# A change to a kernel

A Trainium2 kernel in raw Bass. Each change is traced through the code before it is run; then its result is given, and at the end why.

## The inputs

From the reference program:

~~~python
kernel_name = 'mk_cond_resid_d4_seqx_r4_1ca3c1'
~~~

The reference program's inputs, by name, type and shape:

~~~text
x: float32 [32, 64, 1024]
itok_B_0_15: int32 [32]
itok_B_2_6: int32 [32]
itok_B_78_3631: int32 [32]
itok_B_0_31: int32 [32]
L0_cond_weights: float32 [16, 64, 64]
L1_cond_W_gate: float32 [2752, 1024]
L1_cond_W_up: float32 [2752, 1024]
L1_cond_W_down: float32 [1024, 2752]
L1_cond_A_gate: float32 [1, 16, 16, 1024]
L1_cond_B_gate: float32 [1, 16, 2752, 16]
L1_cond_A_up: float32 [1, 16, 16, 1024]
L1_cond_B_up: float32 [1, 16, 2752, 16]
L1_cond_A_down: float32 [1, 16, 16, 2752]
L1_cond_B_down: float32 [1, 16, 1024, 16]
L2_cond_log_dt: float32 [64]
L2_cond_C: float32 [64, 64, 2]
L2_cond_log_A_real: float32 [64, 64]
L2_cond_A_imag: float32 [64, 64]
L2_cond_D: float32 [64]
L3_cond_weights: float32 [32, 64, 64]
L3_cond_biases: float32 [32, 1, 64]
~~~

## The kernel

This version passes the check below. Parts that the changes do not touch are left out, as marked.

~~~python
from contextlib import ExitStack
import concourse.bass as bass
import numpy as np
from concourse import mybir
ALU = mybir.AluOpType
ACT = mybir.ActivationFunctionType
F32 = mybir.dt.float32
F32R = mybir.dt.float32r
I32 = mybir.dt.int32
P = 128
B, C, T = 32, 64, 1024
F, RANK = 2752, 16
NCOND, NLORA, NSUBJ = 16, 16, 32
NST = 64
NCH = 4
CB = B // NCH
TOK = CB * C
KB = T // P
PAIRS = B // 2
CP = CB // 2
FULL = F // P
# ... lines 22 to 39 stand in the diff
def build(nc, x, cond, lora, length, subj, w0, wgu, wd, agu, ad, bgu, bd, log_dt, c_ri, log_ar, a_im,
          d_skip, w3, bias, out):
    ctx = ExitStack()
    with ctx:
        def sem(name):
            return ctx.enter_context(nc.semaphore(name))
        def dram(name, shape):
# ... lines 47 to 54 stand in the diff
        def place(at, items):
            tiles = []
            for name, shape, dt in items:
                tiles.append(nc.alloc_sbuf_tensor_at(name, shape, dt, offset=at))
# ... lines 59 to 77 stand in the diff
        (ex_x, ex_k, ex_r, ex_p, ex_t, ex_i), at = place(at, [
            (n, [P, 2, C], I32 if n == "ex_i" else F32) for n in "ex_x ex_k ex_r ex_p ex_t ex_i".split()])
        s |= {"dt_": ex_x[:, 0, :], "ea": ex_x[:, 1, :]}
        (jj, ph, drow, last, dexp, vv, ve, uu, ue, ux, rr, ksb, kzero), _ = place(at, [
            ("jj", [P, LS], F32), ("ph", [P, 1], F32), ("drow", [1, C], F32),
            ("last", [1, LS], F32), ("dexp", [1, C, LS], F32),
# ... lines 84 to 93 stand in the diff
        par_in = sem("par_in")
        consts = sem("consts")
        w0_in = sem("w0_in")
        w0_ready = sem("w0_ready")
# ... lines 98 to 103 stand in the diff
        l0_lo = sem("l0_lo")
        raw_in = [sem(f"raw_in{i}") for i in range(2)]
        hi_done = [sem(f"hi_done{i}") for i in range(2)]
        lo_done = [sem(f"lo_done{i}") for i in range(2)]
        unit_done = [sem(f"unit_done{i}") for i in range(2)]
        t_step = sem("t_step")
        t_ready = sem("t_ready")
        silu_done = sem("silu_done")
        mul_done = sem("mul_done")
        act_hi_done = sem("act_hi_done")
        act_done = sem("act_done")
# ... lines 115 to 121 stand in the diff
        x1_in = sem("x1_in")
        toep_in = [sem(f"toep_in{i}") for i in range(TRING)]
        ug_ready = sem("ug_ready")
# ... lines 125 to 133 left out
        CREDIT_CONV, CREDIT_Y, CREDIT_X1 = TRING, 2, 2
# ... lines 135 to 137 left out
        xr = x.rearrange("(c q p) t -> c p q t", c=NCH, q=CP)
        outr = out.rearrange("(n p) t -> n p t", p=P)
        def split_views(u):
# ... lines 141 to 157 stand in the diff
                for q in range(CP):
                    if not (isinstance(c, int) and c == 0):
                        sp.wait_ge(l0_done, (c - 1) * CP + q + 1)
                    sp.dma_start(xn[:, q, :], xr[c, :, q, :]).then_inc(x_in[q], 16)
            def load_unit(c, u, parts):
                i = u % 2
                sp.wait_ge(lo_done[i], nth(c, u))
                for dst, src in parts:
                    sp.dma_start(dst, src).then_inc(raw_in[i], 16)
# ... lines 167 to 173 stand in the diff
                                      agu_of[c, :, u * n + g * n // 2:u * n + (g + 1) * n // 2])
                                     for g in range(2)])
                with sp.Fori(0, FULL) as f:
# ... lines 177 to 187 stand in the diff
                    dst = flat(u % 2, 0, CB * w).rearrange("p (b w) -> p b w", w=w)
                    load_unit(c, u, [(dst[:, b:b + CB // 2, :],
                                      ad_of[c, :, b:b + CB // 2, k0 * RANK:k1 * RANK])
# ... lines 191 to 221 stand in the diff
            for i in range(2):
                sp.wait_ge(out_stored[i], 16 * PAIRS // 2)
        @block.gpsimd
        def _(pool):
            pool.dma_start(ids[0:1, 0, :], cond).then_inc(ids_in, 16)
            pool.dma_start(ids[0:1, 1, :], lora).then_inc(ids_in, 16)
            pool.dma_start(ids[0:1, 2, :], subj).then_inc(ids_in, 16)
            made = [0]
            def const(ins):
                ins.then_inc(consts, 1)
                made[0] += 1
                pool.wait_ge(consts, made[0])
            def select(tile, op, fill, base, pattern, m):
                const(pool.affine_select(out=tile, in_=tile, compare_op=op, fill=fill, base=base,
                                         pattern=pattern, channel_multiplier=m))
# ... lines 237 to 240 left out
            const(pool.memset(last[:, :], 0.0))
            const(pool.memset(last[0:1, LS - 1:LS], 1.0))
            const(pool.memset(dexp[:, :, :], 0.0))
# ... lines 244 to 289 stand in the diff
                    pool.wait_ge(conv_done, g * URING + (j + 1 - URING + CREDIT_CONV))
                    pool.tensor_copy(ug[:, j, :, :].rearrange("p l (c b) -> p l c b", c=NCH),
                                     x1h[:, :, :, :, g * URING + j]).then_inc(ug_ready, 1)
        @block.scalar
        def _(act):
            def load(dst, src):
                act.dma_start(dst, src).then_inc(par_in, 16)
# ... lines 297 to 299 left out
            for g in range(2):
                rows = slice(64 * g, 64 * g + 64)
# ... lines 302 to 321 left out
            act.dma_start(k_dram[:, T:KROW], kzero[:, :]).then_inc(k_stored, 16)
            act.dma_start(k_dram[:, 0:T].rearrange("h (a j) -> a h j", j=LS), ksb[:, :, :]).then_inc(k_stored, 16)
            def hi(c, u):
                i = u % 2
# ... lines 326 to 335 stand in the diff
                for q in range(CP):
                    act.wait_ge(l0_done, c * CP + q + 1)
                    b = L0B + 2 * (q % 2)
                    act.activation(xhi[:, :, q * P:(q + 1) * P],
                                   ps[:, b:b + 2, :].rearrange("p b (k m) -> p (b k) m", m=P),
                                   ACT.Copy).then_inc(l0_hi, 1)
                with act.Fori(0, FULL) as f:
# ... lines 343 to 349 stand in the diff
                    act.activation(silu[:, :], ps[:, GATE, :], ACT.Silu).then_inc(silu_done, 1)
                u = 2 + GU - 1
                hi(c, u)
                hi(c, u + 1)
                act.wait_ge(unit_done[0], nth(c, u) + 1)
                act.wait_ge(mul_done, c * FB + FULL + 1)
                act.activation(silu[0:REST, :], ps[0:REST, GATE, :], ACT.Silu).then_inc(silu_done, 1)
# ... lines 357 to 362 stand in the diff
                hi(c, U_DOWN + 1)
                with act.Fori(0, KB // 2 - 1) as h:
                    for par in range(2):
                        for i in range(2):
# ... lines 367 to 379 stand in the diff
                    act.wait_ge(conv_done, g * TRING + (j + 1))
                    act.activation(toep[:, j, :], rtoep[:, j, ::-1], ACT.Copy).then_inc(toep_ready, 1)
            for n in range(PAIRS):
# ... lines 383 to 386 left out
                act.activation(x2n[:, n % 2, :], ps[:, b:b + 2, :].rearrange("p a t -> p (a t)"),
                               ACT.Copy).then_inc(x2n_ready, 1)
        @block.tensor
        def _(pe):
            def products(bank, w, nblk, r_hi, r_lo, start, stop, first=0):
                for k in range(first, first + nblk):
                    for n, (wt, r) in enumerate(((whi, r_hi), (whi, r_lo), (wlo, r_hi))):
                        ins = pe.matmul(bank, wt[:, w, k, :], r(k), start=start and k == first and n == 0,
                                        stop=stop and k == first + nblk - 1 and n == 2)
                return ins
            pe.wait_ge(kg, KG_UV)
            per_bank = 512 // LS
            for h in range(C):
# ... lines 400 to 403 left out
                ins = pe.matmul(ps[0:LS, h // per_bank, hb * LS:(hb + 1) * LS], uu[:, h, :], vv[:, h, :],
                                start=False, stop=hb == per_bank - 1)
            ins.then_inc(kg, 1)
            pe.wait_ge(w0_ready, 1)
            with pe.Fori(0, NCH) as c:
                pe.wait_ge(x1_ready, c * KB + CREDIT_X1)
                for q in range(CP):
                    pe.wait_ge(x_in[q], c * 16 + 16)
                    if q >= 2:
                        pe.wait_ge(l0_lo, c * CP + q - 1)
                    b = L0B + 2 * (q % 2)
# ... lines 415 to 421 stand in the diff
                    pe.wait_ge(l0_lo, c * CP + 2 * u + 2)
                    pe.wait_ge(lo_done[u], nth(c, u) + 1)
                    t0 = u * TOK // 2
                    products(ps[:, DOWN + u, 0:TOK // 2], u, KB, lambda k: xhi[:, k, t0:t0 + TOK // 2],
                             lambda k: xlo[:, k, t0:t0 + TOK // 2], True, True).then_inc(unit_done[u], 1)
                def x_hi(k):
# ... lines 428 to 436 stand in the diff
                    pe.wait_ge(lo_done[0], nth(c, 2) + f + 1)
                    products(ps[:, GATE, :], 0, KB, x_hi, x_lo, True, False)
                    pe.wait_ge(t_ready, c * 5 + 5)
                    lora_b(ps[:, GATE, :], 0, KB, 0).then_inc(unit_done[0], 1)
                    pe.wait_ge(mul_done, c * FB + f + 1)
                    pe.wait_ge(lo_done[1], nth(c, 2) + f + 1)
                    products(ps[:, UP, :], 1, KB, x_hi, x_lo, True, False)
                    lora_b(ps[:, UP, :], 1, KB, 1).then_inc(unit_done[1], 1)
                u = 2 + GU - 1
# ... lines 446 to 477 stand in the diff
                    pe.wait_ge(toep_ready, h + (1 + TRING))
                    pe.wait_ge(ug_ready, h + 1)
                    pe.wait_ge(y_done, h + (1 + CREDIT_Y - 2))
                    y = ps[:, j % 2, 0:KB * B]
                    u = ug[:, j % URING, :, :].rearrange("p l b -> p (l b)")
                    for d in range(KB):
                        ins = pe.matmul(y[:, d * B:], toep[:, j, d * P:(d + 1) * P], u[:, 0:(KB - d) * B],
                                        start=d == 0, stop=d == KB - 1)
                    ins.then_inc(conv_done, 1)
            pe.wait_ge(x2_done, C + CREDIT_Y)
            pe.wait_ge(w3_ready, 1)
            def turn(n):
                if n >= 2:
                    pe.wait_ge(x2n_ready, n - 1)
                for k in range(KB):
                    ins = pe.transpose(ps[:, 2 * (n % 2) + k // 4, (k % 4) * P:(k % 4) * P + P],
                                       x1s[:, n // CP, k, (n % CP) * P:(n % CP) * P + P], ident[:, :])
                ins.then_inc(turned, 1)
            turn(0)
            for n in range(PAIRS):
                if n + 1 < PAIRS:
                    turn(n + 1)
                pe.wait_ge(x2n_ready, n + 1)
# ... lines 501 to 507 stand in the diff
        def _(dve):
            for i in range(2):
                dve.sem_inc(lo_done[i], 1)
                dve.sem_inc(unit_done[i], 1)
                dve.sem_inc(x1_stored[i], 16)
            dve.sem_inc(silu_done, 1)
            dve.sem_inc(mul_done, 1)
            dve.sem_inc(act_done, 1)
            dve.sem_inc(t_ready, 1)
            dve.sem_inc(x2_done, CREDIT_Y)
            dve.sem_inc(x1_ready, CREDIT_X1)
            dve.sem_inc(conv_done, CREDIT_CONV)
            dve.sem_inc(toep_ready, TRING)
            dve.sem_inc(y_done, CREDIT_Y)
            step = [0]
            def did(ins):
                ins.then_inc(kg, 1)
# ... lines 525 to 643 left out
            after()
            did(tt(uu[:, :, :], uu[:, :, :], ux[:, :, :], ALU.add))
# ... lines 646 to 707 stand in the diff
                    dve.wait_ge(l0_hi, c * CP + q + 1)
                    b = L0B + 2 * (q % 2)
                    sl = slice(q * P, (q + 1) * P)
# ... lines 711 to 730 stand in the diff
                            gate_up(c, f - 1, full, ps[:, UP, :])
                u = 2 + GU - 1
                lo(c, u)
                dve.wait_ge(unit_done[1], nth(c, u - 1) + 1)
                gate_up(c, FULL - 1, full, ps[:, UP, :])
                lo(c, u + 1)
                lo(c, u + 2)
                gate_up(c, FULL, slice(0, REST), ps[REST:P, GATE, :])
# ... lines 739 to 768 stand in the diff
                    h = g * 2 + j
                    dve.wait_ge(conv_done, h + (1 + CREDIT_CONV))
# ... lines 771 to 775 left out
                    tt(xh, xh, yv[:, j, :, :].rearrange("p l (c b) -> p l c b", c=NCH),
                       ALU.add).then_inc(x2_done, 1)
            for n in range(PAIRS):
# ... lines 779 to 781 left out
                ts(ostage[:, n % 2, :], ps[:, 4 + 2 * (n % 2):6 + 2 * (n % 2), :].rearrange("p a t -> p (a t)"),
                   bcol[:, n:n + 1], None, ALU.add).then_inc(out_ready, 1)
def blocks(a, n):
    return a.reshape(n, P, -1).transpose(1, 0, 2)
def kernel(x, itok_B_0_15, itok_B_2_6, itok_B_78_3631, itok_B_0_31, L0_cond_weights, L1_cond_W_gate,
# ... lines 787 to 792 left out
    cut = FULL * P
# ... lines 794 to 798 left out
    wgu = w.reshape(KB, P, GU, P).transpose(2, 1, 0, 3)
    bg = n(L1_cond_B_gate)[0].transpose(0, 2, 1).reshape(NLORA * RANK, F)
# ... lines 801 to 815 stand in the diff
        "w0": n(L0_cond_weights), "wgu": wgu, "wd": wd, "agu": agu, "ad": ad, "bgu": bgu, "bd": bd,
        "log_dt": n(L2_cond_log_dt), "c_ri": n(L2_cond_C).transpose(2, 1, 0), "log_ar": n(L2_cond_log_A_real).T,
# ... lines 818 to 828 left out
~~~

## The check

Each version is built for the chip and then run in the instruction-level simulator with its race detector on. The run must end, and the outputs must be finite and agree with the reference within bounds. A version can fail by a data race, a semaphore race, a deadlock, NaN or inf, wrong values, a read of memory that it has not written, or a refusal by the build. The simulator fills memory that was never written with NaN and refuses most reads of bytes that still belong to an earlier tile.

## Change 1, to the kernel above

~~~diff
--- before.py
+++ after.py
@@ -22,18 +22,20 @@
 REST = F - FULL * P
 FB = FULL + 1
 GU = 2 * FULL + 1
-HALF = FB // 2
+D0 = 12
+HB = CB // 2
+HT = TOK // 2
 AD_UNITS = ((0, 8), (8, 15), (15, 22))
 UNITS = 2 + GU + len(AD_UNITS) + 2 * KB
 U_DOWN = 2 + GU + len(AD_UNITS)
 US = UNITS // 2
-assert REST * 2 == P and UNITS % 2 == 0 and U_DOWN % 2 == 0 and TOK == 512
+assert REST * 2 == P and HB * RANK * 2 == P and UNITS % 2 == 0 and U_DOWN % 2 == 0 and TOK == 512
 LS = 32
 KROW = T + P
 TRING, URING = 4, 4
 ROUND = 1.5 * 2.0 ** 23
 LN2_HI, LN2_LO = 0.693359375, -2.12194440e-4
-CONSTS_KERNEL, CONSTS = 6, 19
+CONSTS_KERNEL, CONSTS = 6, 16
 KG_TH, KG_EXP, KG_SIN = 17, 24, 42
 KG_UV = 83
 TWO_PI = 6.283185
@@ -47,8 +49,8 @@
             return nc.dram_tensor(name, shape, F32).ap()
         agu_of = dram("agu_of_batches", (NCH, P, CB * 2 * KB * RANK))
         ad_of = dram("ad_of_batches", (NCH, P, CB, FB * RANK))
-        bgu_of = dram("bgu_of_batches", (NCH, P, (GU + 1) * P))
-        bd_of = dram("bd_of_batches", (NCH, P, T))
+        bgu_of = dram("bgu_of_batches", (NCH, P, GU + 1, 2, P))
+        bd_of = dram("bd_of_batches", (NCH, P, KB, 2, P))
         x1_dram = dram("x1_dram", (NCH, P, KB, TOK))
         k_dram = dram("k_dram", (C, KROW))
         base = (nc.sbuf_base + 63) // 64 * 64
@@ -59,19 +61,25 @@
                 at += (int(np.prod(shape[1:])) * 4 + 63) // 64 * 64
             assert at <= nc.sbuf_usable_end, (at, nc.sbuf_usable_end)
             return tiles, at
-        (ids, ident, w0bd, mask4, mask8, len_i, len_f), at = place(base, [
-            ("ids", [1, 4, B], I32), ("ident", [P, P], F32), ("w0bd", [P, PAIRS, P], F32),
-            ("mask4", [P, CB // 2], F32), ("mask8", [P, CB], F32),
-            ("len_i", [P, B], I32), ("len_f", [P, B], F32)])
+        (ids, ident, wbd, mask4, len_i, len_f, mask, bcol, ug), at = place(base, [
+            ("ids", [1, 4, B], I32), ("ident", [P, P], F32), ("wbd", [P, PAIRS, P], F32),
+            ("mask4", [P, HB], F32),
+            ("len_i", [P, B], I32), ("len_f", [P, B], F32),
+            ("mask", [P, KB, B], F32), ("bcol", [P, PAIRS], F32), ("ug", [P, URING, KB, B], F32)])
         stage_base = at
-        (xn, xhi, xlo, raw, whi, wlo, t_hi, t_lo, t32, silu, act32, x1out), at = place(stage_base, [
-            ("xn", [P, CP, T], F32), ("xhi", [P, KB, TOK], F32R), ("xlo", [P, KB, TOK], F32R),
+        (xn,), at = place(stage_base, [("xn", [P, CP, T], F32)])
+        (t32, silu, act32, x1out, spare), at = place(at, [
+            ("t32", [P, TOK], F32), ("silu", [P, TOK], F32), ("act32", [P, TOK], F32),
+            ("x1out", [P, 2, TOK], F32), ("spare", [P, KB - 5, TOK], F32)])
+        (xlo, xhi), raw_base = place(at, [("xlo", [P, KB, TOK], F32R), ("xhi", [P, KB, TOK], F32R)])
+        (x1s,), end = place(stage_base, [("x1s", [P, NCH, KB, TOK], F32)])
+        assert end == raw_base
+        (raw, whi, wlo, t_hl), at = place(raw_base, [
             ("raw", [P, 2, 12, P], F32), ("whi", [P, 2, 12, P], F32R), ("wlo", [P, 2, 12, P], F32R),
-            ("t_hi", [P, 2, TOK], F32R), ("t_lo", [P, 2, TOK], F32R), ("t32", [P, TOK], F32),
-            ("silu", [P, TOK], F32), ("act32", [P, TOK], F32), ("x1out", [P, 2, TOK], F32)])
+            ("t_hl", [P, 2, 2, HT], F32R)])
         act_base = at
         (act_hi, act_lo), at = place(act_base, [
-            ("act_hi", [P, FB, TOK], F32R), ("act_lo", [P, FB, TOK], F32R)])
+            ("act_hi", [P, FB, TOK], F32R), ("act_lo", [P, FULL, TOK], F32R)])
         small = "aim cre cim adt w1 w2 adt32 wc tmp th s1 c1 sh em er ei n2 qr qi cr ci al be".split()
         sm, at = place(act_base, [("s4_" + n, [P, C], F32) for n in small])
         s = dict(zip(small, sm))
@@ -84,10 +92,10 @@
             ("vv", [P, C, LS], F32), ("ve", [P, C, LS], F32), ("uu", [P, C, LS], F32),
             ("ue", [P, C, LS], F32), ("ux", [P, C, LS], F32), ("rr", [P, C, LS], F32),
             ("ksb", [LS, C, LS], F32), ("kzero", [C, P], F32)])
-        (rtoep, toep, mask, yv, ug, bcol, w3bd, x2n, ostage, x1s), _ = place(stage_base, [
-            ("rtoep", [P, TRING, T], F32), ("toep", [P, TRING, T], F32), ("mask", [P, KB, B], F32), ("yv", [P, 2, KB, B], F32),
-            ("ug", [P, URING, KB, B], F32), ("bcol", [P, PAIRS], F32), ("w3bd", [P, PAIRS, P], F32),
-            ("x2n", [P, 2, T], F32), ("ostage", [P, 2, T], F32), ("x1s", [P, NCH, KB, TOK], F32)])
+        (rtoep, toep, yv, x2n, ostage), _ = place(raw_base, [
+            ("rtoep", [P, TRING, T], F32), ("toep", [P, TRING, T], F32), ("yv", [P, 2, KB, B], F32),
+            ("x2n", [P, 2, T], F32), ("ostage", [P, 2, T], F32)])
+        RAW_TILES = 2 * 12 * P // T
         ps = ctx.enter_context(nc.psum_tensor("ps", [P, 8, 512], F32))
         GATE, UP, DOWN, TDB, L0B = 0, 1, 2, 6, 4
         ids_in = sem("ids_in")
@@ -98,6 +106,7 @@
         gathered = sem("gathered")
         kg = sem("kernel_step")
         k_stored = sem("k_stored")
+        silu_table = sem("silu_table")
         x_in = [sem(f"x_in{q}") for q in range(CP)]
         l0_done = sem("l0_done")
         l0_hi = sem("l0_hi")
@@ -115,7 +124,6 @@
         res_step = sem("res_step")
         x1_ready = sem("x1_ready")
         x1_stored = [sem(f"x1_stored{i}") for i in range(2)]
-        conv_init = sem("conv_init")
         mask_ready = sem("mask_ready")
         w3_in = sem("w3_in")
         w3_ready = sem("w3_ready")
@@ -141,17 +149,18 @@
             i = u % 2
             if u < 2:
                 r = raw[:, i, 0:KB, :].rearrange("p a b -> p (a b)").rearrange(
-                    "p (b g k r) -> p g b k r", b=CB // 2, g=2, r=RANK)
-                return [(r[:, g], lambda t, g=g: t[:, i, 0:KB, :].rearrange(
-                    "p k (g b r) -> p g b k r", g=2, r=RANK)[:, g]) for g in range(2)]
+                    "p (b g k r) -> p g b k r", b=HB, g=2, r=RANK)
+                v = [t[:, i, 0:KB, :].rearrange("p k (g b r) -> p g b k r", g=2, r=RANK) for t in (whi, wlo)]
+                return [(r[:, g], v[0][:, g], v[1][:, g]) for g in range(2)]
             if U_DOWN > u >= 2 + GU:
                 k0, k1 = AD_UNITS[u - 2 - GU]
                 n = k1 - k0
                 r = raw[:, i, 0:n, :].rearrange("p a b -> p (a b)").rearrange(
-                    "p (b k r) -> p b k r", b=CB, r=RANK)
-                return [(r, lambda t: t[:, i, 0:n, :].rearrange("p k (b r) -> p b k r", r=RANK))]
-            n = KB + 2 if u == 1 + GU else KB + 1 if u < U_DOWN else HALF + u % 2
-            return [(raw[:, i, 0:n, :], lambda t: t[:, i, 0:n, :])]
+                    "p (f b k r) -> p f b k r", f=2, b=HB, r=RANK)
+                v = [t[:, i, 0:n, :].rearrange("p k (s b r) -> p s b k r", s=2, r=RANK) for t in (whi, wlo)]
+                return [(r[:, f], v[f][:, 0], v[f][:, 1]) for f in range(2)]
+            n = KB + 4 if u == 1 + GU else KB + 2 if u < U_DOWN else D0
+            return [(raw[:, i, 0:n, :], whi[:, i, 0:n, :], wlo[:, i, 0:n, :])]
         @block.sync
         def _(sp):
             def load_x(c):
@@ -167,7 +176,7 @@
             def flat(i, a, b):
                 return raw[:, i, :, :].rearrange("p a b -> p (a b)")[:, a:b]
             def chunk(c, last):
-                sp.wait_ge(gathered, (c * CB + CB) * 16 * 4)
+                sp.wait_ge(gathered, (c * CB + CB) * 16 * 6)
                 n = CB // 2 * 2 * KB * RANK
                 for u in range(2):
                     load_unit(c, u, [(flat(u, g * n // 2, (g + 1) * n // 2),
@@ -177,11 +186,12 @@
                     for g in range(2):
                         sp.wait_ge(lo_done[g], nth(c, 2) + f)
                         sp.dma_start(raw[:, g, 0:KB, :], wgu[2 * f + g]).then_inc(raw_in[g], 16)
-                        sp.dma_start(raw[:, g, KB, :],
-                                     bgu_of[c, :, bass.ds((2 * f + g) * P, P)]).then_inc(raw_in[g], 16)
+                        sp.dma_start(raw[:, g, KB:KB + 2, :], bgu_of[c, :, bass.ds(2 * f + g, 1)].rearrange(
+                            "p o f m -> p (o f) m")).then_inc(raw_in[g], 16)
                 u = 2 + GU - 1
                 load_unit(c, u, [(raw[:, 0, 0:KB, :], wgu[GU - 1]),
-                                 (flat(0, KB * P, (KB + 2) * P), bgu_of[c, :, (GU - 1) * P:(GU + 1) * P])])
+                                 (raw[:, 0, KB:KB + 4, :],
+                                  bgu_of[c, :, GU - 1:GU + 1].rearrange("p o f m -> p (o f) m"))])
                 for n, (k0, k1) in enumerate(AD_UNITS):
                     u = 2 + GU + n
                     w = (k1 - k0) * RANK
@@ -191,31 +201,58 @@
                                      for b in (0, CB // 2)])
                 if not last:
                     load_x(c + 1)
-                with sp.Fori(0, KB) as lb:
+                else:
+                    sp.wait_ge(l0_done, NCH * CP)
+                    for i in range(2):
+                        sp.wait_ge(x1_stored[i], 16 + 16 * (NCH - 1) * KB // 2)
+                    sp.dma_start(x1s[:, 0, :, :], x1_dram[0]).then_inc(x1_in, 16)
+                def load_down(lb):
                     for i in range(2):
                         sp.wait_ge(lo_done[i], nth(c, U_DOWN) + lb)
                         if i == 0:
-                            sp.dma_start(raw[:, 0, 0:6, :], wd[lb, 0, :, 0:6, :]).then_inc(raw_in[0], 16)
-                            sp.dma_start(raw[:, 0, 6:HALF, :], wd[lb, 0, :, 6:HALF, :]).then_inc(raw_in[0], 16)
+                            for k in (0, D0 // 2):
+                                sp.dma_start(raw[:, 0, k:k + D0 // 2, :],
+                                             wd[lb, :, k:k + D0 // 2, :]).then_inc(raw_in[0], 16)
                         else:
-                            sp.dma_start(raw[:, 1, 0:HALF, :], wd[lb, 1]).then_inc(raw_in[1], 16)
-                            sp.dma_start(raw[:, 1, HALF, :],
-                                         bd_of[c, :, bass.ds(lb * P, P)]).then_inc(raw_in[1], 16)
+                            sp.dma_start(raw[:, 1, 0:FB - D0, :], wd[lb, :, D0:FB, :]).then_inc(raw_in[1], 16)
+                            sp.dma_start(raw[:, 1, FB - D0:D0, :], bd_of[c, :, bass.ds(lb, 1)].rearrange(
+                                "p o f m -> p (o f) m")).then_inc(raw_in[1], 16)
+                if not last:
+                    with sp.Fori(0, KB) as lb:
+                        load_down(lb)
+                    return
+                for lb in range(2):
+                    load_down(lb)
+                sp.wait_ge(t_ready, 1 + NCH * 5)
+                sp.wait_ge(act_done, 1 + NCH * FB)
+                sp.dma_start(x1s[:, 1, :, :], x1_dram[1]).then_inc(x1_in, 16)
+                with sp.Fori(2, KB) as lb:
+                    load_down(lb)
             load_x(0)
             with sp.Fori(0, NCH - 1) as c:
                 chunk(c, False)
             chunk(NCH - 1, True)
-            sp.wait_ge(unit_done[1], NCH * US + 1)
+            def load_x1(k0, k1):
+                sp.wait_ge(x1_ready, CREDIT_X1 + (NCH - 1) * KB + k1)
+                sp.dma_start(x1s[:, 2, k0:k1, :], x1_dram[2, :, k0:k1, :]).then_inc(x1_in, 16)
+            kt = bass.AP(k_dram.tensor, 0, [[KROW, C], [1, P], [1, T]])
+            def load_toep(h, j):
+                sp.dma_start(rtoep[:, j, :], kt[h]).then_inc(toep_in[j], 16)
+            load_x1(0, KB - 2)
+            load_x1(KB - 2, KB - 1)
+            sp.wait_ge(k_stored, 32)
             for i in range(2):
-                sp.wait_ge(x1_stored[i], 16 + 16 * NCH * KB // 2)
-            for c in range(NCH):
-                sp.dma_start(x1s[:, c, :, :], x1_dram[c]).then_inc(x1_in, 16)
-            sp.wait_ge(k_stored, 32)
-            kt = bass.AP(k_dram.tensor, 0, [[KROW, C], [1, P], [1, T]])
-            with sp.Fori(0, C // TRING) as g:
+                sp.wait_ge(lo_done[i], 1 + NCH * US)
+            for j in range(RAW_TILES):
+                load_toep(j, j)
+            load_x1(KB - 1, KB)
+            sp.wait_ge(unit_done[1], 1 + NCH * US)
+            for j in range(RAW_TILES, TRING):
+                load_toep(j, j)
+            with sp.Fori(1, C // TRING) as g:
                 for j in range(TRING):
                     sp.wait_ge(toep_ready, g * TRING + (j + 1))
-                    sp.dma_start(rtoep[:, j, :], kt[g * TRING + j]).then_inc(toep_in[j], 16)
+                    load_toep(g * TRING + j, j)
             for n in range(PAIRS):
                 sp.wait_ge(out_ready, n + 1)
                 sp.dma_start(outr[n], ostage[:, n % 2, :]).then_inc(out_stored[n % 2], 16)
@@ -244,46 +281,49 @@
             assert made[0] == CONSTS_KERNEL
             const(pool.memset(ident[:, :], 0.0))
             select(ident[:, :], ALU.not_equal, 1.0, 0, [[-1, P]], 1)
-            halves = [(mask4[64 * g:64 * g + 64, :], CB // 2) for g in range(2)]
-            for m, n in [(mask8[:, :], CB)] + halves:
+            for m in (mask4[0:64, :], mask4[64:P, :]):
                 const(pool.memset(m, 0.5))
-                select(m, ALU.is_ge, 0.0, 0, [[-RANK, n]], 1)
-                select(m, ALU.is_ge, 0.0, RANK - 1, [[RANK, n]], -1)
+                select(m, ALU.is_ge, 0.0, 0, [[-RANK, HB]], 1)
+                select(m, ALU.is_ge, 0.0, RANK - 1, [[RANK, HB]], -1)
             const(pool.memset(kzero[:, :], 0.0))
-            const(pool.memset(w0bd[:, :, :], 0.0))
+            const(pool.memset(wbd[:, :, :], 0.0))
             assert made[0] == CONSTS
             pool.wait_ge(ids_in, 48)
-            w0v = w0bd[:, :, :].rearrange("p n (g d) -> p n g d", g=2)
+            wv = wbd[:, :, :].rearrange("p n (g d) -> p n g d", g=2)
             with pool.Fori(0, PAIRS) as n:
                 for g in range(2):
                     k = pool.value_load(ids[0:1, 0, bass.ds(2 * n + g, 1)], min_val=0, max_val=NCOND - 1)
-                    pool.dma_start(w0v[64 * g:64 * g + 64, bass.ds(n, 1), g, :],
+                    pool.dma_start(wv[64 * g:64 * g + 64, bass.ds(n, 1), g, :],
                                    w0[bass.ds(k, 1)].rearrange("o c d -> c o d")).then_inc(w0_in, 16)
             with pool.Fori(0, NCH) as c:
-                with pool.Fori(0, CB) as b:
-                    k = pool.value_load(ids[0:1, 1, bass.ds(c * CB + b, 1)], min_val=0, max_val=NLORA - 1)
-                    wa = 2 * KB * RANK
-                    pool.dma_start(agu_of[c, :, bass.ds(b * wa, wa)], agu[k]).then_inc(gathered, 16)
-                    pool.dma_start(bgu_of[c, bass.ds(b * RANK, RANK), :], bgu[k]).then_inc(gathered, 16)
-                    pool.dma_start(ad_of[c, :, b, :], ad[k]).then_inc(gathered, 16)
-                    pool.dma_start(bd_of[c, bass.ds(b * RANK, RANK), :], bd[k]).then_inc(gathered, 16)
-                pool.wait_ge(gathered, (c * CB + CB) * 16 * 4)
-            pool.wait_ge(unit_done[1], NCH * US + 1)
-            for i in range(2):
-                pool.wait_ge(x1_stored[i], 16 + 16 * NCH * KB // 2)
-            pool.memset(w3bd[:, :, :], 0.0).then_inc(conv_init, 1)
+                for half in range(2):
+                    with pool.Fori(0, HB) as b:
+                        k = pool.value_load(ids[0:1, 1, bass.ds(c * CB + b + half * HB, 1)], min_val=0,
+                                            max_val=NLORA - 1)
+                        wa = 2 * KB * RANK
+                        pool.dma_start(agu_of[c, :, bass.ds((b + half * HB) * wa, wa)],
+                                       agu[k]).then_inc(gathered, 16)
+                        pool.dma_start(ad_of[c, :, b + half * HB, :], ad[k]).then_inc(gathered, 16)
+                        for twice in range(2):
+                            rows = bass.ds(b * RANK + twice * HB * RANK, RANK)
+                            pool.dma_start(bgu_of[c, rows, :, half, :], bgu[k]).then_inc(gathered, 16)
+                            pool.dma_start(bd_of[c, rows, :, half, :], bd[k]).then_inc(gathered, 16)
+                pool.wait_ge(gathered, (c * CB + CB) * 16 * 6)
             pool.iota(mask[:, :, :], pattern=[[P, KB], [0, B]], base=0, channel_multiplier=1,
                       allow_small_or_imprecise_dtypes=True).then_inc(mask_ready, 1)
-            pool.wait_ge(conv_init, 1)
-            w3v = w3bd[:, :, :].rearrange("p n (g d) -> p n g d", g=2)
+            pool.wait_ge(l0_done, NCH * CP)
             with pool.Fori(0, PAIRS) as n:
                 for g in range(2):
                     k = pool.value_load(ids[0:1, 2, bass.ds(2 * n + g, 1)], min_val=0, max_val=NSUBJ - 1)
-                    pool.dma_start(w3v[64 * g:64 * g + 64, bass.ds(n, 1), g, :],
+                    pool.dma_start(wv[64 * g:64 * g + 64, bass.ds(n, 1), g, :],
                                    w3[bass.ds(k, 1)].rearrange("o c d -> c o d")).then_inc(w3_in, 16)
                     pool.dma_start(bcol[64 * g:64 * g + 64, bass.ds(n, 1)],
                                    bias[bass.ds(k, 1), :].rearrange("o d -> d o")).then_inc(w3_in, 16)
-            pool.wait_ge(x1_in, 16 * NCH)
+            pool.wait_ge(w3_in, 2 * 16 * B)
+            pool.tensor_tensor(wbd[:, :, :], wbd[:, :, :], ident[:, :].unsqueeze(1).to_broadcast([P, PAIRS, P]),
+                               ALU.add).then_inc(w3_ready, 1)
+            pool.wait_ge(x1_in, 16 * 5)
+            pool.wait_ge(x1_ready, CREDIT_X1 + NCH * KB)
             x1h = x1s[:, :, :, :].rearrange("p c l (b h) -> p l c b h", h=C)
             with pool.Fori(0, C // URING) as g:
                 for j in range(URING):
@@ -326,10 +366,12 @@
                 n = nth(c, u)
                 act.wait_ge(raw_in[i], n * 32)
                 act.wait_ge(unit_done[i], n)
-                for r, w in split_views(u):
-                    ins = act.activation(w(whi), r, ACT.Copy)
+                for r, w_hi, _ in split_views(u):
+                    ins = act.activation(w_hi, r, ACT.Copy)
                 ins.then_inc(hi_done[i], 1)
-            with act.Fori(0, NCH) as c:
+            act.activation(silu[0:1, 0:1], drow[0:1, 0:1], ACT.Silu).then_inc(silu_table, 1)
+            act.wait_ge(silu_table, 1)
+            def chunk(c, last):
                 hi(c, 0)
                 hi(c, 1)
                 act.wait_ge(x1_ready, c * KB + CREDIT_X1)
@@ -343,7 +385,7 @@
                     for g in range(2):
                         act.wait_ge(raw_in[g], (nth(c, 2) + f) * 32)
                         act.wait_ge(unit_done[g], nth(c, 2) + f)
-                        act.activation(whi[:, g, 0:KB + 1, :], raw[:, g, 0:KB + 1, :],
+                        act.activation(whi[:, g, 0:KB + 2, :], raw[:, g, 0:KB + 2, :],
                                        ACT.Copy).then_inc(hi_done[g], 1)
                     act.wait_ge(unit_done[0], nth(c, 2) + f + 1)
                     act.wait_ge(mul_done, c * FB + f + 1)
@@ -357,6 +399,8 @@
                 hi(c, u + 2)
                 hi(c, u + 3)
                 def store(lb, par):
+                    if last:
+                        return
                     act.wait_ge(x1_ready, c * KB + lb + (1 + CREDIT_X1))
                     act.dma_start(x1_dram[c, :, lb, :], x1out[:, par, :]).then_inc(x1_stored[par], 16)
                 hi(c, U_DOWN)
@@ -367,13 +411,16 @@
                             n = nth(c, U_DOWN) + h * 2 + (par + 1)
                             act.wait_ge(raw_in[i], n * 32)
                             act.wait_ge(unit_done[i], n)
-                            act.activation(whi[:, i, 0:HALF + i, :], raw[:, i, 0:HALF + i, :],
-                                           ACT.Copy).then_inc(hi_done[i], 1)
+                            act.activation(whi[:, i, :, :], raw[:, i, :, :], ACT.Copy).then_inc(hi_done[i], 1)
                         store(h * 2 + par, par)
                 hi(c, UNITS - 2)
                 hi(c, UNITS - 1)
                 store(KB - 2, 0)
                 store(KB - 1, 1)
+            with act.Fori(0, NCH - 1) as c:
+                chunk(c, False)
+            chunk(NCH - 1, True)
+            act.wait_ge(unit_done[1], 1 + NCH * US)
             with act.Fori(0, C // TRING) as g:
                 for j in range(TRING):
                     act.wait_ge(toep_in[j], g * 16 + 16)
@@ -415,7 +462,7 @@
                     for k in range(KB):
                         ins = pe.matmul(ps[:, b + k // 4, (k % 4) * P:(k % 4) * P + P],
                                         xn[:, q, k * P:(k + 1) * P],
-                                        w0bd[:, bass.ds(c * CP + q, 1), :].rearrange("p o d -> p (o d)"),
+                                        wbd[:, bass.ds(c * CP + q, 1), :].rearrange("p o d -> p (o d)"),
                                         start=True, stop=True)
                     ins.then_inc(l0_done, 1)
                 for u in range(2):
@@ -428,9 +475,11 @@
                     return xhi[:, k, :]
                 def x_lo(k):
                     return xlo[:, k, :]
-                def lora_b(bank, w, k, g, cols=slice(0, P)):
-                    for n, (wt, t) in enumerate(((whi, t_hi), (whi, t_lo), (wlo, t_hi))):
-                        ins = pe.matmul(bank, wt[:, w, k, cols], t[:, g, :], start=False, stop=n == 2)
+                def lora_b(bank, w, k, g, stop=True):
+                    for half in range(2):
+                        for n, wt in enumerate((whi, wlo)):
+                            ins = pe.matmul(bank[:, half * HT:half * HT + HT], wt[:, w, k + half, :],
+                                            t_hl[:, g, half, :], start=False, stop=stop and half == 1 and n == 1)
                     return ins
                 with pe.Fori(0, FULL) as f:
                     pe.wait_ge(silu_done, c * FB + f + 1)
@@ -446,32 +495,37 @@
                 pe.wait_ge(silu_done, c * FB + FULL + 1)
                 pe.wait_ge(lo_done[0], nth(c, u) + 1)
                 products(ps[:, GATE, :], 0, KB, x_hi, x_lo, True, False)
-                lora_rest = ((whi, t_hi), (whi, t_lo), (wlo, t_hi))
-                for n, (wt, t) in enumerate(lora_rest):
-                    pe.matmul(ps[:, GATE, :], wt[:, 0, KB, :], t[:, 0, :], start=False, stop=False)
-                for n, (wt, t) in enumerate(lora_rest):
-                    ins = pe.matmul(ps[:, GATE, :], wt[:, 0, KB + 1, :], t[:, 1, :], start=False, stop=n == 2)
-                ins.then_inc(unit_done[0], 1)
+                lora_b(ps[:, GATE, :], 0, KB, 0, stop=False)
+                lora_b(ps[:, GATE, :], 0, KB + 2, 1).then_inc(unit_done[0], 1)
                 for n, (k0, k1) in enumerate(AD_UNITS):
                     u = 2 + GU + n
                     pe.wait_ge(act_done, c * FB + k1 + 1)
                     pe.wait_ge(lo_done[u % 2], nth(c, u) + 1)
-                    products(ps[:, TDB, :], u % 2, k1 - k0, lambda k: act_hi[:, k0 + k, :],
-                             lambda k: act_lo[:, k0 + k, :], n == 0,
-                             n == len(AD_UNITS) - 1).then_inc(unit_done[u % 2], 1)
+                    for k in range(k0, k1):
+                        for half in range(2):
+                            w = (whi, wlo)[half][:, u % 2, k - k0, :]
+                            cols = slice(half * HT, half * HT + HT)
+                            ins = pe.matmul(ps[:, TDB + half, 0:HT], w, act_hi[:, k, cols], start=k == 0,
+                                            stop=k == FULL)
+                            if k < FULL:
+                                ins = pe.matmul(ps[0:P // 2, TDB + half, 0:HT], w[:, 0:P // 2], act_lo[:, k, cols],
+                                                start=False, stop=False)
+                    ins.then_inc(unit_done[u % 2], 1)
                 with pe.Fori(0, KB // 2) as h:
                     for par in range(2):
                         bank = ps[:, DOWN + par, :]
                         n = nth(c, U_DOWN) + h * 2 + par
                         pe.wait_ge(x1_ready, c * KB + h * 2 + (par + CREDIT_X1 - 1))
                         pe.wait_ge(lo_done[0], n + 1)
-                        products(bank, 0, HALF, lambda k: act_hi[:, k, :], lambda k: act_lo[:, k, :],
+                        products(bank, 0, D0, lambda k: act_hi[:, k, :], lambda k: act_lo[:, k, :],
                                  True, False).then_inc(unit_done[0], 1)
                         pe.wait_ge(lo_done[1], n + 1)
-                        products(bank, 1, HALF, lambda k: act_hi[:, HALF + k, :],
-                                 lambda k: act_lo[:, HALF + k, :], False, False)
+                        products(bank, 1, FULL - D0, lambda k: act_hi[:, D0 + k, :],
+                                 lambda k: act_lo[:, D0 + k, :], False, False)
+                        for wt in (whi, wlo):
+                            pe.matmul(bank, wt[:, 1, FULL - D0, :], act_hi[:, FULL, :], start=False, stop=False)
                         pe.wait_ge(t_ready, c * 5 + 6)
-                        lora_b(bank, 1, HALF, 0).then_inc(unit_done[1], 1)
+                        lora_b(bank, 1, FB - D0, 0).then_inc(unit_done[1], 1)
             with pe.Fori(0, C // TRING) as g:
                 for j in range(TRING):
                     h = g * TRING + j
@@ -501,7 +555,7 @@
                 if n >= 2:
                     pe.wait_ge(out_ready, n - 1)
                 for k in range(2):
-                    ins = pe.matmul(ps[:, 4 + 2 * (n % 2) + k, :], w3bd[:, n, :],
+                    ins = pe.matmul(ps[:, 4 + 2 * (n % 2) + k, :], wbd[:, n, :],
                                     x2n[:, n % 2, k * 512:(k + 1) * 512], start=True, stop=True)
                 ins.then_inc(l3_done, 1)
         @block.vector
@@ -646,62 +700,82 @@
             assert step[0] == KG_UV, step
             dve.wait_ge(consts, CONSTS)
             dve.wait_ge(w0_in, 16 * B)
-            tt(w0bd[:, :, :], w0bd[:, :, :], ident[:, :].unsqueeze(1).to_broadcast([P, PAIRS, P]),
+            tt(wbd[:, :, :], wbd[:, :, :], ident[:, :].unsqueeze(1).to_broadcast([P, PAIRS, P]),
                ALU.add).then_inc(w0_ready, 1)
-            dve.memset(t_hi[:, :, :].bitcast(F32), 0.0).then_inc(t_step, 1)
-            dve.memset(t_lo[:, :, :].bitcast(F32), 0.0).then_inc(t_step, 1)
             step[0] += 1
             after()
             did(dve.tensor_copy(ksb[:, :, :].rearrange("p h j -> p (h j)"),
                                 ps[0:LS, 0:4, :].rearrange("p a b -> p (a b)")))
             dve.wait_ge(k_stored, 32)
-            dve.memset(act_hi[REST:P, FB - 1, :].bitcast(F32), 0.0).then_inc(t_step, 1)
-            dve.memset(act_lo[REST:P, FB - 1, :].bitcast(F32), 0.0).then_inc(t_step, 1)
-            dve.wait_ge(t_step, 5)
             def f32(t):
                 return t.bitcast(F32)
             def lo(c, u):
                 i = u % 2
                 dve.wait_ge(hi_done[i], nth(c, u))
-                for r, w in split_views(u):
-                    ins = tt(w(wlo), r, f32(w(whi)), ALU.subtract)
+                for r, w_hi, w_lo in split_views(u):
+                    ins = tt(w_lo, r, f32(w_hi), ALU.subtract)
                 ins.then_inc(lo_done[i], 1)
-            TS0 = 5
+            TS0 = 1
             TSC = 10
-            def lora_t(c, piece, src, rows, cols, g, m, bats):
-                n = TS0 + 2 * piece
-                base_ = c * TSC
-                dve.wait_ge(t_ready, c * 5 + (piece + 1))
-                dst = t32[rows, cols].rearrange("p (b n) -> p b n", b=bats)
-                tt(dst, src.rearrange("p (b n) -> p b n", b=bats),
-                   m.unsqueeze(2).to_broadcast([src.shape[0], bats, C]), ALU.mult).then_inc(t_step, 1)
-                dve.wait_ge(t_step, base_ + n + 1)
-                dve.tensor_copy(t_hi[rows, g, cols], t32[rows, cols]).then_inc(t_step, 1)
-                dve.wait_ge(t_step, base_ + n + 2)
-                tt(t_lo[rows, g, cols], t32[rows, cols], f32(t_hi[rows, g, cols]),
-                   ALU.subtract).then_inc(t_ready, 1)
+            def lora_t_gate_up(c, u):
+                n = c * TSC + TS0 + 3 * u
+                dve.wait_ge(t_ready, c * 5 + 1)
+                cols = slice(u * HT, u * HT + HT)
+                tt(t32[:, cols].rearrange("p (b n) -> p b n", n=C),
+                   ps[:, DOWN + u, 0:HT].rearrange("p (b n) -> p b n", n=C),
+                   mask4[:, :].unsqueeze(2).to_broadcast([P, HB, C]), ALU.mult).then_inc(t_step, 1)
+                dve.wait_ge(t_step, n + 1)
+                for g in range(2):
+                    mine = slice(64 * g, 64 * g + 64)
+                    dve.tensor_copy(t_hl[mine, g, u, :], t32[mine, cols]).then_inc(t_step, 1)
+                for g in range(2):
+                    mine, other = slice(64 * g, 64 * g + 64), slice(64 - 64 * g, P - 64 * g)
+                    dve.wait_ge(t_step, n + 2 + g)
+                    tt(t_hl[other, g, u, :], t32[mine, cols], f32(t_hl[mine, g, u, :]),
+                       ALU.subtract).then_inc(t_ready, 1)
+            def lora_t_down(c):
+                n = c * TSC + TS0 + 6
+                top = t32[0:64, :]
+                halves = top.rearrange("p (f n) -> p f n", n=HT)
+                dve.wait_ge(t_ready, c * 5 + 5)
+                dve.tensor_copy(halves, ps[64:P, TDB:TDB + 2, 0:HT]).then_inc(t_step, 1)
+                dve.wait_ge(t_step, n + 1)
+                tt(halves, halves, ps[0:64, TDB:TDB + 2, 0:HT], ALU.add).then_inc(t_step, 1)
+                dve.wait_ge(t_step, n + 2)
+                by_batch = top.rearrange("p (f b n) -> p f b n", f=2, n=C)
+                tt(by_batch, by_batch, mask4[0:64, :].unsqueeze(1).unsqueeze(3).to_broadcast([64, 2, HB, C]),
+                   ALU.mult).then_inc(t_step, 1)
+                dve.wait_ge(t_step, n + 3)
+                dve.tensor_copy(t_hl[0:64, 0, :, :], halves).then_inc(t_step, 1)
+                dve.wait_ge(t_step, n + 4)
+                tt(t_hl[64:P, 0, :, :], halves, f32(t_hl[0:64, 0, :, :]), ALU.subtract).then_inc(t_ready, 1)
+            full = slice(0, P)
             def gate_up(c, f, rows, up):
                 n = c * FB + f
                 dve.wait_ge(silu_done, n + 2)
                 dve.wait_ge(act_done, n + 1)
                 tt(act32[rows, :], silu[rows, :], up, ALU.mult).then_inc(mul_done, 1)
                 dve.wait_ge(mul_done, n + 2)
-                a_hi = act_hi[rows, bass.ds(f, 1), :].rearrange("p o t -> p (o t)")
-                a_lo = act_lo[rows, bass.ds(f, 1), :].rearrange("p o t -> p (o t)")
+                if rows == full:
+                    a_hi, a_lo = (t[:, bass.ds(f, 1), :].rearrange("p o t -> p (o t)") for t in (act_hi, act_lo))
+                else:
+                    a_hi, a_lo = act_hi[rows, FULL, :], act_hi[REST:P, FULL, :]
                 dve.tensor_copy(a_hi, act32[rows, :]).then_inc(act_hi_done, 1)
                 dve.wait_ge(act_hi_done, n + 1)
                 tt(a_lo, act32[rows, :], f32(a_hi), ALU.subtract).then_inc(act_done, 1)
-            def residual(c, lb, par, free):
+            def residual(c, lb, par, last):
                 dve.wait_ge(unit_done[1], nth(c, U_DOWN + 1) + lb + 1)
-                dve.wait_ge(x1_stored[par], free)
-                o = x1out[:, par, :]
+                if last:
+                    o = x1s[:, NCH - 1, bass.ds(lb, 1), :].rearrange("p o t -> p (o t)")
+                else:
+                    dve.wait_ge(x1_stored[par], c * (KB // 2 * 16) + (lb - par) * 8 + 16)
+                    o = x1out[:, par, :]
                 tt(o, ps[:, DOWN + par, :], f32(xhi[:, bass.ds(lb, 1), :]).rearrange("p o t -> p (o t)"),
                    ALU.add).then_inc(res_step, 1)
                 dve.wait_ge(res_step, c * KB + lb + 1)
                 tt(o, o, f32(xlo[:, bass.ds(lb, 1), :]).rearrange("p o t -> p (o t)"),
                    ALU.add).then_inc(x1_ready, 1)
-            full = slice(0, P)
-            with dve.Fori(0, NCH) as c:
+            def chunk(c, last):
                 lo(c, 0)
                 lo(c, 1)
                 for q in range(CP):
@@ -711,20 +785,14 @@
                     tt(xlo[:, :, sl], ps[:, b:b + 2, :].rearrange("p b (k m) -> p (b k) m", m=P),
                        f32(xhi[:, :, sl]), ALU.subtract).then_inc(l0_lo, 1)
                 lo(c, 2)
-                piece = 0
                 for u in range(2):
                     dve.wait_ge(unit_done[u], nth(c, u) + 1)
-                    for g in range(2):
-                        rows = slice(64 * u, 64 * u + 64)
-                        cols = slice(u * TOK // 2, (u + 1) * TOK // 2)
-                        lora_t(c, piece, ps[64 * g:64 * g + 64, DOWN + u, 0:TOK // 2], rows, cols, g,
-                               mask4[64 * g:64 * g + 64, :], CB // 2)
-                        piece += 1
+                    lora_t_gate_up(c, u)
                 lo(c, 3)
                 with dve.Fori(1, FULL) as f:
                     for g in range(2):
                         dve.wait_ge(hi_done[g], nth(c, 2) + f)
-                        tt(wlo[:, g, 0:KB + 1, :], raw[:, g, 0:KB + 1, :], f32(whi[:, g, 0:KB + 1, :]),
+                        tt(wlo[:, g, 0:KB + 2, :], raw[:, g, 0:KB + 2, :], f32(whi[:, g, 0:KB + 2, :]),
                            ALU.subtract).then_inc(lo_done[g], 1)
                         if g == 0:
                             dve.wait_ge(unit_done[1], nth(c, 2) + f)
@@ -739,30 +807,30 @@
                 lo(c, u + 3)
                 lo(c, U_DOWN)
                 dve.wait_ge(unit_done[1], nth(c, U_DOWN - 1) + 1)
-                lora_t(c, 4, ps[:, TDB, :], full, slice(0, TOK), 0, mask8[:, :], CB)
+                lora_t_down(c)
                 lo(c, U_DOWN + 1)
                 with dve.Fori(0, KB // 2 - 1) as h:
                     for par in range(2):
                         lb = h * 2 + par
                         for i in range(2):
                             dve.wait_ge(hi_done[i], nth(c, U_DOWN) + lb + 1)
-                            tt(wlo[:, i, 0:HALF + i, :], raw[:, i, 0:HALF + i, :],
-                               f32(whi[:, i, 0:HALF + i, :]), ALU.subtract).then_inc(lo_done[i], 1)
+                            tt(wlo[:, i, :, :], raw[:, i, :, :], f32(whi[:, i, :, :]), ALU.subtract).then_inc(lo_done[i], 1)
                             if i == 0:
-                                residual(c, lb, par, (c * (KB // 2) + h) * 16 + 16)
+                                residual(c, lb, par, last)
                 for lb in (KB - 2, KB - 1):
                     if lb == KB - 2:
                         lo(c, U_DOWN + 2 * (KB - 1))
-                    residual(c, lb, lb % 2, (c * (KB // 2) + lb // 2) * 16 + 16)
+                    residual(c, lb, lb % 2, last)
                     if lb == KB - 2:
                         lo(c, U_DOWN + 2 * (KB - 1) + 1)
+            with dve.Fori(0, NCH - 1) as c:
+                chunk(c, False)
             dve.wait_ge(mask_ready, 1)
-            dve.wait_ge(w3_in, 2 * 16 * B)
-            tt(w3bd[:, :, :], w3bd[:, :, :], ident[:, :].unsqueeze(1).to_broadcast([P, PAIRS, P]),
-               ALU.add).then_inc(w3_ready, 1)
             tt(mask[:, :, :], mask[:, :, :], len_f[:, :].unsqueeze(1).to_broadcast([P, KB, B]),
                ALU.is_lt).then_inc(mask_ready, 1)
+            chunk(NCH - 1, True)
             dve.wait_ge(mask_ready, 2)
+            dve.wait_ge(x1_in, 16 * 5)
             x1h = x1s[:, :, :, :].rearrange("p c l (b h) -> p l c b h", h=C)
             with dve.Fori(0, C // 2) as g:
                 for j in range(2):
@@ -801,15 +869,16 @@
     bu = n(L1_cond_B_up)[0].transpose(0, 2, 1).reshape(NLORA * RANK, F)
     zero = np.zeros((NLORA * RANK, REST), np.float32)
     bgu = np.concatenate([gate_up_blocks(bg, bu, 0).reshape(NLORA * RANK, -1), bg[:, cut:], zero, zero,
-                          bu[:, cut:]], 1).reshape(NLORA, RANK, (GU + 1) * P)
+                          bu[:, cut:]], 1).reshape(NLORA, RANK, GU + 1, P)
     a = np.stack([n(L1_cond_A_gate)[0], n(L1_cond_A_up)[0]], 1)
     agu = a.reshape(NLORA, 2, RANK, KB, P).transpose(0, 4, 1, 3, 2).reshape(NLORA, P, -1)
-    pad = FB * P - F
-    ad = np.pad(n(L1_cond_A_down)[0], ((0, 0), (0, 0), (0, pad)))
+    ad = n(L1_cond_A_down)[0]
+    ad = np.concatenate([ad, ad[:, :, cut:]], 2)
     ad = ad.reshape(NLORA, RANK, FB, P).transpose(0, 3, 2, 1).reshape(NLORA, P, -1)
-    wd = np.pad(n(L1_cond_W_down).T, ((0, pad), (0, 0)))
-    wd = wd.reshape(2, HALF, P, KB, P).transpose(3, 0, 2, 1, 4)
-    bd = n(L1_cond_B_down)[0].transpose(0, 2, 1)
+    wd = n(L1_cond_W_down).T
+    wd = np.concatenate([wd, wd[cut:]], 0)
+    wd = wd.reshape(FB, P, KB, P).transpose(2, 1, 0, 3)
+    bd = n(L1_cond_B_down)[0].transpose(0, 2, 1).reshape(NLORA, RANK, KB, P)
     arrays = {
         "x": n(x).reshape(B * C, T), "cond": n(itok_B_0_15).reshape(1, B), "lora": n(itok_B_2_6).reshape(1, B),
         "length": n(itok_B_78_3631), "subj": n(itok_B_0_31).reshape(1, B),
~~~

### Trace

**1. Hunks in order.**
- Constants: HALF goes; D0=12, HB=4, HT=256 arrive; CONSTS 19→16.
- DRAM: `bgu_of` and `bd_of` gain a half axis.
- SBUF: `wbd`, `mask`, `bcol`, `ug` move to the base; `x1s` overlays `xn`…`xhi`; conv tiles overlay `raw`…; `t_hl` replaces `t_hi`/`t_lo`; `act_lo` has FULL blocks.
- Semaphores: `silu_table` in, `conv_init` out.
- `split_views` returns triples; AD units put hi and lo side by side.
- sync: new DMA shapes, early `x1s` loads, `rtoep` prefetch.
- gpsimd: gathers per half, twice; w3 goes into `wbd`; Pool does the ident add.
- scalar: Silu preload, peeled last chunk, wait before conv.
- tensor: new `lora_b`, AD on banks 6 and 7, 12/10 down split.
- vector: new LoRA routines, packed rest block, in-place last residual, mask moved.
- Host: rest rows duplicated.

**2. Sizes.** B=32 gives CB=8, CP=4, PAIRS=16, TOK=512, FULL=21, FB=22, UNITS=2+43+3+16=64, US=32. From `stage_base`: `xn` 16384; `t32`, `silu`, `act32` 6144; `x1out` 4096; `spare` 6144; `xlo` and `xhi` 32768. The sum is 65536, and `x1s` is 4·8·512·4=65536, so `assert end == raw_base` holds. `x1s[0]` is `xn`, `[1]` the middle, `[2]` `xlo`, `[3]` `xhi`.
Base tiles: 512+512+8192+64+128+128+1024+64+4096=14720. Stage 65536, raw group 3·12288+4096=40960, act 45056+43008=88064. Total 209280. The Trainium skill's SBUF page gives about 208 KiB usable, leaving about 3,500; the value of `nc.sbuf_base` is not printed. It likely fits. The visible kernel-phase tiles need 5888+3072+66624=75584 from `act_base`, below 88064.

**3. Constants.** 6, ident 2, two masks of 3, kzero, wbd: 16. `assert made[0] == CONSTS` holds.

**4. Gathers.** Per batch there are agu, ad, two bgu and two bd: 6 DMAs, 768 per chunk, matching `(c * CB + CB) * 16 * 6`. The Pool waits per chunk, so no later chunk can fill the count. Rows b·16 and 64+b·16 cover all 128 for each half, so no row is unwritten.

**5. Raw layout.** Gate/up units hold 8+2 blocks and the rest unit 8+4=12. Down unit 0 takes 12, unit 1 takes 10+2. Each unit has two DMAs, 32 increments, matching `n * 32`. `whi[:, i, :, :]` therefore reads only filled blocks. `wd` padded to 2816 rows reshapes to (8,128,22,128).

**6. AD units.** `v[f][:, 0]` and `v[f][:, 1]` put half f's hi columns at 0–63 and lo at 64–127, in `whi` for f=0 and `wlo` for f=1. ACT now writes `wlo`: does PE still read it? `act.wait_ge(unit_done[i], n)` covers PE's last use, and DVE's earlier write precedes that use through `lo_done`. DVE's lo follows `hi_done`. Closed.

**7. AD matmuls.** start is at k=0 for banks 6 and 7 separately, over all quadrants, so neither clears the other. `act_lo` adds on rows 0–63 only, k≤20, within its 21 blocks. At k=21 `act_hi` holds hi rows 0–63 and lo rows 64–127, with duplicated weights. Does bank 7 clash with L0 at q=1,3? This chunk's PE has waited `l0_lo`; the next waits `x1_ready`, which DVE raises after `lora_t_down`. Closed.

**8. LoRA counts.** Old TS0=5 with four removed memsets implies one hidden increment, hence TS0=1. Chunk 0, u=0: n=1; multiply makes 2, copies make 3 and 4; waits are 2, 3, 4. u=1 starts at n=4. Down starts at 7 and ends at 11, which is next chunk's n. `t_ready` adds 4+1 per chunk: PE waits 5 and 6, DVE 1 and 5. Correct in chunk 3 too: 20 and 21.
`t_hl` for g=0 has hi in the lower half, g=1 the reverse; duplicated B rows make both right. Each slot's 128 rows are written, so dropping the memsets leaves nothing unread-safe. In `lora_t_down`, each instruction has at most one PSUM input, and every two-SBUF-input operation starts both in one quadrant. PE's reads of the old `t_hl` precede the awaited AD `unit_done[1]`.

**9. lora_b.** The opening product with start covers the whole bank; both 256-column halves then accumulate. Rest unit uses blocks 8,9 and 10,11; down uses 10,11. Indices agree.

**10. Early x1s loads.** `x1s[0]` over `xn` waits `l0_done` 16, PE's last read. `x1_stored` at 16+16·12=208 means all three chunks' stores landed. `x1s[1]` waits `t_ready` 21 and `act_done` 1+88=89, after the last reads of `t32`, `silu`, `act32`; `x1out` is released by 208. Can that wait block lb=2 for ever? `lora_t_down` needs only AD units, already loaded. No cycle.
`x1s[2]` pieces wait 32, 33, 34 on `x1_ready`: each `xlo` slice is read by then. `x1_in` totals 5·16=80.

**11. In-place residual.** `x1s[:, 3, lb]` is exactly `xhi[:, lb]`. Is an fp32 `tensor_tensor` with output on its input safe? Addresses coincide element for element, so no shifted overlap. PE's `xhi` reads precede the awaited down `unit_done`; `res_step` orders the second add.

**12. rtoep and conv tiles.** Three tiles are 12288 bytes, exactly `raw`; they wait `lo_done` 129 on both parities, after ACT and DVE reads. Tile 3 lies on `whi` and waits `unit_done[1]` 129. `toep` lies on `whi`/`wlo`: ACT's new wait has the same 129. `yv` lies on `wlo` but is reached after `conv_done`. Group 1 waits `toep_ready` 5..8, meaning tile j was consumed. ACT's `toep_in` starts at 16. Counts agree.

**13. wbd reuse.** w3 DMAs follow `l0_done` 16. Ident is nonzero only in diagonal blocks, which the DMAs overwrite whole; off-diagonals remain zero. Pool waits 1024, both its w3 and bias DMAs, before the add. DVE's lost `w3_in` wait protected `bcol`; the path is now `w3_ready`, PE, `l3_done`. The final loop's wait on it is left out, but PE data is read there.

**14. Rest and preload.** The rest block writes all 128 rows of `act_hi[:, 21]`. `drow`'s writer is left out; ACT issues the preload after storing `ksb`, the kernel's end product. Its read precedes DVE's `act_hi` writes through `silu_done`. The mask wait before chunk 3 depends only on gathers, which need no DVE progress.

**15. Weighing.** No fault was found. The riskiest new access is the `x1s[1]` DMA over live scratch, closed by `sp.wait_ge(act_done, 1 + NCH * FB)` with `t_ready` and 208. Residual doubt lies in the unseen `sbuf_base` and left-out lines. The forecast is that the version passes.

Verdict before the run: it passes the check (chance of passing: 83 in 100).

### Result

The version passed the check.

## Why change 1 passed

A near version failed with a data race:

~~~text
RaceCondition: Single-core race (core 0)
WRITE(wlo_69) without proper synchronization with prior op READ(wlo_69) which is PE instruction #1416, but this WRITE is only synchronized with PE instructions through #1415.
Prior Instruction I-1786 :  PE Matmult out=[dt.float32@ps_set+3584:[[4096, 64], [1, 256]]] in=[dt.float32r@act_lo_72_set+7424:[[10752, 128], [1, 256]], dt.float32r@wlo_69_set+768:[[3072, 128], [1, 64]]] start_tensor_calc=False stop_tensor_calc=False tile_size=(128, 64) tile_position=(0, 0) 
[cut]
~~~

From that version to this one:

~~~diff
--- before.py
+++ after.py
@@ -509,6 +509,6 @@
                                             stop=k == FULL)
                             if k < FULL:
-                                pe.matmul(ps[0:P // 2, TDB + half, 0:HT], w[:, 0:P // 2], act_lo[:, k, cols],
-                                          start=False, stop=False)
+                                ins = pe.matmul(ps[0:P // 2, TDB + half, 0:HT], w[:, 0:P // 2], act_lo[:, k, cols],
+                                                start=False, stop=False)
                     ins.then_inc(unit_done[u % 2], 1)
                 with pe.Fori(0, KB // 2) as h:
~~~

The place that could most easily have broken is the unit-release increment after the A-down matmuls. `split_views` now places halves of the A-down weights in both `whi` and `wlo`, and for `k < FULL` the last matmul is the `act_lo` one. The printed `ins = pe.matmul(ps[0:P // 2, TDB + half, 0:HT], ...)` makes `ins.then_inc(unit_done[u % 2], 1)` sit on it.

The near version left that matmul unassigned, so the increment sat on the preceding `act_hi` matmul. Its message fits exactly: `act_lo` offset 7424 = 14·512+256 is k=14, half 1; `wlo` offset 768 is slot 0, block 6; `ps` offset 3584 is bank 7. That is the last matmul of unit (8, 15), u=46. Synchronization reached #1415, but the read is #1416. The message cuts off the writer; likely it is DVE's `lo(c, U_DOWN)`, the next writer of that slot of `wlo`, reached through ACT's `unit_done` wait and `hi_done`.

Unit (0, 8) leaves only block 7 uncovered, and unit (15, 22) rewrites blocks 0 to 6. Unit (15, 22) ends at k=21, where no `act_lo` matmul follows.

The deciding rule, from the PSUM page: an engine-attached increment fires when that instruction completes. The TensorE page adds that matmuls complete in program order, so an earlier one does not cover a later one.

On a chip. No chip run of this version is shown, and a pass in the simulator leaves that open.

The trace in hindsight. The forecast was right. No conclusion of a step on ordering is false here. Step 10 is incomplete where it says `lora_t_down` needs only AD units: DVE runs `lo(c, U_DOWN)` before it, so it also needs the first down unit, which `load_down` has loaded before that wait.

Step 6 came nearest: it asks about the new `wlo` writer and closes on `act.wait_ge(unit_done[i], n)`, saying it "covers PE's last use". That holds only because `ins` is rebound on the `act_lo` matmul; neither step 6 nor step 7 looked at which matmul carries the increment, the one point the near version broke.

Steps 2 (`sbuf_base`), 8 (the hidden `t_step` increment), 12 (the `yv` order), 13 (`bcol`'s final wait) and 14 (`drow`'s writer) rest on left-out lines. The pass settles the space doubt and, in the simulator, the ordering doubts.

To carry over. When a change adds a matmul at the end of a loop whose completion increment releases the weight buffers, check for every loop exit that the increment is attached to the last matmul that reads them or to a later one.
